# Ordering the layer-0 key rotation on GpSimd against the per-head query and key work

A Trainium2 kernel in raw Bass, reviewed for correctness before it was run.

## The reference

~~~python
import numpy as np
import jax
import jax.numpy as jnp
def _softmax(x, axis=-1):
    return jax.nn.softmax(x, axis=axis)
def _gelu(x):
    return jax.nn.gelu(x, approximate=True)
def _silu(x):
    return jax.nn.silu(x)
def _sigmoid(x):
    return jax.nn.sigmoid(x)
def _layernorm(x, axis=-1, eps=1e-05):
    m = jnp.mean(x, axis=axis, keepdims=True)
    v = jnp.var(x, axis=axis, keepdims=True)
    return (x - m) / jnp.sqrt(v + eps)
def _scatter_add(tgt, idx, src, axis=0):
    return tgt.at[idx].add(src)
def _segment_sum(src, seg, n):
    return jax.ops.segment_sum(src, seg, n)
kernel_name = 'mk_prb_d2_jaxref_r8_5363b2'
def setup_inputs(seed: int=0):
    np.random.seed(seed)
    _w = jnp.asarray
    def _L0_attn_setup():
        import jax, jax.numpy as jnp
        import numpy as np
        B, N, E = (2, 256, 256)
        H, D = (16, 128)
        BASE = 10000.0
        def rope(t, offset=0):
            d = t.shape[-1]
            pos = jnp.arange(t.shape[1], dtype=jnp.float32) + offset
            inv = BASE ** (-jnp.arange(0, d, 2, dtype=jnp.float32) / d)
            ang = pos[:, None] * inv[None, :]
            cos = jnp.cos(ang)[None, :, None, :]
            sin = jnp.sin(ang)[None, :, None, :]
            t1, t2 = (t[..., :d // 2], t[..., d // 2:])
            return jnp.concatenate([t1 * cos - t2 * sin, t2 * cos + t1 * sin], axis=-1)
        key = jax.random.key(seed)
        ks = jax.random.split(key, 6)
        s = lambda k, shape, fan: jax.random.normal(k, shape, jnp.float32) / np.sqrt(fan)
        return {'x': jax.random.normal(ks[0], (B, N, E), jnp.float32), 'Wq': s(ks[1], (H * D, E), E), 'Wkv': s(ks[2], (2 * D, E), E), 'Wkvh': s(ks[3], (2 * H, E), E), 'Wg': s(ks[4], (2 * H, E), E), 'Wout': s(ks[5], (E, H * D), H * D)}
    _L0_attn_in = _L0_attn_setup()
    def _L0_ffn_setup():
        import jax, jax.numpy as jnp
        import numpy as np
        NUM_EXPERTS = 32
        TOP_K = 4
        HIDDEN = 256
        INTER = 96
        key = jax.random.key(seed)
        k1, k2, k3, k4 = jax.random.split(key, 4)
        hidden_states = jax.random.normal(k1, (4, 64, HIDDEN), dtype=jnp.float32)
        gate = jax.random.normal(k2, (HIDDEN, NUM_EXPERTS), dtype=jnp.float32) * 0.02
        gate_up_proj = jax.random.normal(k3, (NUM_EXPERTS, HIDDEN, 2 * INTER), dtype=jnp.float32) * 0.02
        down_proj = jax.random.normal(k4, (NUM_EXPERTS, INTER, HIDDEN), dtype=jnp.float32) * 0.02
        return {'hidden_states': hidden_states, 'gate': gate, 'gate_up_proj': gate_up_proj, 'down_proj': down_proj}
    _L0_ffn_in = _L0_ffn_setup()
    def _L1_attn_setup():
        import jax, jax.numpy as jnp
        import numpy as np
        N_Q, N_KV = (16, 4)
        def _rope(x):
            d = x.shape[-1]
            T = x.shape[-2]
            inv_freq = 1.0 / 10000.0 ** (jnp.arange(d // 2, dtype=jnp.float32) * 2.0 / d)
            emb = jnp.arange(T, dtype=jnp.float32)[:, None] * inv_freq[None, :]
            cos, sin = (jnp.cos(emb), jnp.sin(emb))
            x1, x2 = (x[..., 0::2], x[..., 1::2])
            return jnp.concatenate([x1 * cos - x2 * sin, x1 * sin + x2 * cos], axis=-1)
        key = jax.random.key(seed)
        ks = jax.random.split(key, 5)
        B, T, C = (4, 256, 256)
        g = N_Q // N_KV
        Ckv = C // g
        s = 0.02
        return {'x': jax.random.normal(ks[0], (B, T, C), dtype=jnp.float32), 'Wq': jax.random.normal(ks[1], (C, C), dtype=jnp.float32) * s, 'bq': jnp.zeros((C,), dtype=jnp.float32), 'Wk': jax.random.normal(ks[2], (C, Ckv), dtype=jnp.float32) * s, 'bk': jnp.zeros((Ckv,), dtype=jnp.float32), 'Wv': jax.random.normal(ks[3], (C, Ckv), dtype=jnp.float32) * s, 'bv': jnp.zeros((Ckv,), dtype=jnp.float32), 'Wo': jax.random.normal(ks[4], (Ckv, C), dtype=jnp.float32) * s, 'bo': jnp.zeros((C,), dtype=jnp.float32)}
    _L1_attn_in = _L1_attn_setup()
    def _L1_ffn_setup():
        import jax, jax.numpy as jnp
        import numpy as np
        H = 256
        I = 128
        E = 32
        K = 4
        N_SHARED = 1
        EPS = 1e-06
        def _rmsnorm(x, w, eps=EPS):
            var = jnp.mean(jnp.square(x), axis=-1, keepdims=True)
            return x * jax.lax.rsqrt(var + eps) * w
        def _moe_core(x, gate_w, w13, w2):
            T = x.shape[0]
            N = T * K
            C = 2 * N // E
            logits = jnp.einsum('th,eh->te', x.astype(jnp.float32), gate_w.astype(jnp.float32))
            scores = jax.nn.softmax(logits, axis=-1)
            topk_w, topk_ids = jax.lax.top_k(scores, K)
            topk_w = topk_w / jnp.sum(topk_w, axis=-1, keepdims=True)
            flat_ids = topk_ids.reshape(-1)
            flat_w = topk_w.reshape(-1)
            order = jnp.argsort(flat_ids)
            sorted_eid = flat_ids[order]
            tok = order // K
            counts = jnp.zeros((E,), jnp.int32).at[flat_ids].add(1)
            starts = jnp.cumsum(counts) - counts
            pos = jnp.arange(N) - starts[sorted_eid]
            buf = jnp.zeros((E, C, x.shape[1]), x.dtype).at[sorted_eid, pos].set(x[tok], mode='drop')
            gu = jnp.einsum('ech,ehf->ecf', buf, w13)
            g, u = jnp.split(gu, 2, axis=-1)
            act = jax.nn.silu(g) * u
            eo = jnp.einsum('eci,eih->ech', act, w2)
            out_slots = eo[sorted_eid, pos]
            routed = jnp.zeros_like(x).at[tok].add(out_slots * flat_w[order][:, None])
            return routed
        key = jax.random.key(seed)
        ks = jax.random.split(key, 8)
        s = 1.0 / np.sqrt(H)
        si = 1.0 / np.sqrt(I)
        return {'hidden_states': jax.random.normal(ks[0], (1, 512, H), jnp.float32), 'norm_w': jnp.ones((H,), jnp.float32), 'gate_w': jax.random.normal(ks[1], (E, H), jnp.float32) * s, 'w13': jax.random.normal(ks[2], (E, H, 2 * I), jnp.float32) * s, 'w2': jax.random.normal(ks[3], (E, I, H), jnp.float32) * si, 'shared_gate_w': jax.random.normal(ks[4], (H, I * N_SHARED), jnp.float32) * s, 'shared_up_w': jax.random.normal(ks[5], (H, I * N_SHARED), jnp.float32) * s, 'shared_down_w': jax.random.normal(ks[6], (I * N_SHARED, H), jnp.float32) * si}
    _L1_ffn_in = _L1_ffn_setup()
    _d = {'L0_attn_x': _L0_attn_in['x'], 'L0_attn_Wq': _L0_attn_in['Wq'], 'L0_attn_Wkv': _L0_attn_in['Wkv'], 'L0_attn_Wkvh': _L0_attn_in['Wkvh'], 'L0_attn_Wg': _L0_attn_in['Wg'], 'L0_attn_Wout': _L0_attn_in['Wout'], 'L0_ffn_gate': _L0_ffn_in['gate'], 'L0_ffn_gate_up_proj': _L0_ffn_in['gate_up_proj'], 'L0_ffn_down_proj': _L0_ffn_in['down_proj'], 'L1_attn_Wq': _L1_attn_in['Wq'], 'L1_attn_bq': _L1_attn_in['bq'], 'L1_attn_Wk': _L1_attn_in['Wk'], 'L1_attn_bk': _L1_attn_in['bk'], 'L1_attn_Wv': _L1_attn_in['Wv'], 'L1_attn_bv': _L1_attn_in['bv'], 'L1_attn_Wo': _L1_attn_in['Wo'], 'L1_attn_bo': _L1_attn_in['bo'], 'L1_ffn_norm_w': _L1_ffn_in['norm_w'], 'L1_ffn_gate_w': _L1_ffn_in['gate_w'], 'L1_ffn_w13': _L1_ffn_in['w13'], 'L1_ffn_w2': _L1_ffn_in['w2'], 'L1_ffn_shared_gate_w': _L1_ffn_in['shared_gate_w'], 'L1_ffn_shared_up_w': _L1_ffn_in['shared_up_w'], 'L1_ffn_shared_down_w': _L1_ffn_in['shared_down_w']}
    _x0 = _d['L0_attn_x']
    _d['L0_attn_x'] = jax.random.normal(jax.random.fold_in(jax.random.key(seed), 1), (4, 512, 256), dtype=_x0.dtype)
    del _x0
    return _d
def reference(L0_attn_x, L0_attn_Wq, L0_attn_Wkv, L0_attn_Wkvh, L0_attn_Wg, L0_attn_Wout, L0_ffn_gate, L0_ffn_gate_up_proj, L0_ffn_down_proj, L1_attn_Wq, L1_attn_bq, L1_attn_Wk, L1_attn_bk, L1_attn_Wv, L1_attn_bv, L1_attn_Wo, L1_attn_bo, L1_ffn_norm_w, L1_ffn_gate_w, L1_ffn_w13, L1_ffn_w2, L1_ffn_shared_gate_w, L1_ffn_shared_up_w, L1_ffn_shared_down_w):
    def _L0_attn_ref(x, Wq, Wkv, Wkvh, Wg, Wout):
        import jax, jax.numpy as jnp
        import numpy as np
        B, N, E = (2, 256, 256)
        H, D = (16, 128)
        BASE = 10000.0
        def rope(t, offset=0):
            d = t.shape[-1]
            pos = jnp.arange(t.shape[1], dtype=jnp.float32) + offset
            inv = BASE ** (-jnp.arange(0, d, 2, dtype=jnp.float32) / d)
            ang = pos[:, None] * inv[None, :]
            cos = jnp.cos(ang)[None, :, None, :]
            sin = jnp.sin(ang)[None, :, None, :]
            t1, t2 = (t[..., :d // 2], t[..., d // 2:])
            return jnp.concatenate([t1 * cos - t2 * sin, t2 * cos + t1 * sin], axis=-1)
        b, n, _ = x.shape
        q = (x @ Wq.T).reshape(b, n, H, D)
        kv = x @ Wkv.T
        kv_head = x @ Wkvh.T
        g = x @ Wg.T
        log_f = jnp.concatenate([jnp.zeros((b, 1, 2 * H), jnp.float32), jax.nn.log_sigmoid(g)], axis=1)
        log_f_cumsum = jnp.cumsum(log_f, axis=1)[:, :-1]
        kv_head = kv_head * jnp.exp(log_f_cumsum)
        kv_head = jnp.cumsum(kv_head, axis=1)
        kp, vp = (kv[..., :D], kv[..., D:])
        kh, vh = (kv_head[..., :H], kv_head[..., H:])
        k = jnp.einsum('bnd,bnh->bnhd', kp, kh)
        v = jnp.einsum('bnd,bnh->bnhd', vp, vh)
        q = rope(q)
        k = rope(k)
        scale = 1.0 / np.sqrt(D)
        scores = jnp.einsum('bnhd,bmhd->bhnm', q, k) * scale
        mask = jnp.tril(jnp.ones((n, n), bool))
        scores = jnp.where(mask[None, None], scores, -jnp.inf)
        p = jax.nn.softmax(scores, axis=-1)
        o = jnp.einsum('bhnm,bmhd->bnhd', p, v).reshape(b, n, H * D)
        return o @ Wout.T
    def _L0_ffn_ref(hidden_states, gate, gate_up_proj, down_proj):
        import jax, jax.numpy as jnp
        import numpy as np
        NUM_EXPERTS = 32
        TOP_K = 4
        HIDDEN = 256
        INTER = 96
        batch_size = hidden_states.shape[0]
        x = hidden_states.reshape(-1, HIDDEN)
        num_tokens = x.shape[0]
        router_logits = jnp.einsum('TD,DE->TE', x, gate)
        routing_weights = jax.nn.softmax(router_logits.astype(jnp.float32), axis=-1)
        top_k_weights, top_k_indices = jax.lax.top_k(routing_weights, TOP_K)
        top_k_weights = top_k_weights / top_k_weights.sum(axis=-1, keepdims=True)
        top_k_weights = top_k_weights.astype(x.dtype)
        router_weights = jnp.zeros((num_tokens, NUM_EXPERTS), dtype=x.dtype)
        token_indices = jnp.broadcast_to(jnp.arange(num_tokens)[:, None], top_k_indices.shape)
        router_weights = router_weights.at[token_indices, top_k_indices].set(top_k_weights)
        gate_up = jnp.einsum('TD,EDF->TEF', x, gate_up_proj)
        g, u = jnp.split(gate_up, 2, axis=-1)
        gated = u * jax.nn.silu(g)
        next_states = jnp.einsum('TEF,EFD->TED', gated, down_proj)
        next_states = (next_states * router_weights[..., None]).sum(axis=1)
        return next_states.reshape(batch_size, -1, HIDDEN)
    def _L1_attn_ref(x, Wq, bq, Wk, bk, Wv, bv, Wo, bo):
        import jax, jax.numpy as jnp
        import numpy as np
        N_Q, N_KV = (16, 4)
        def _rope(x):
            d = x.shape[-1]
            T = x.shape[-2]
            inv_freq = 1.0 / 10000.0 ** (jnp.arange(d // 2, dtype=jnp.float32) * 2.0 / d)
            emb = jnp.arange(T, dtype=jnp.float32)[:, None] * inv_freq[None, :]
            cos, sin = (jnp.cos(emb), jnp.sin(emb))
            x1, x2 = (x[..., 0::2], x[..., 1::2])
            return jnp.concatenate([x1 * cos - x2 * sin, x1 * sin + x2 * cos], axis=-1)
        B, T, C = x.shape
        g = N_Q // N_KV
        d = C // N_Q
        q = (x @ Wq + bq).reshape(B, T, N_Q, d).transpose(0, 2, 1, 3)
        k = (x @ Wk + bk).reshape(B, T, N_KV, d).transpose(0, 2, 1, 3)
        v = (x @ Wv + bv).reshape(B, T, N_KV, d).transpose(0, 2, 1, 3)
        q = _rope(q)
        k = _rope(k)
        qg = q.reshape(B, N_KV, g, T, d)
        scores = jnp.einsum('bhgnd,bhsd->bhns', qg, k) * (1.0 / jnp.sqrt(jnp.float32(d)))
        mask = jnp.tril(jnp.ones((T, T), dtype=bool))
        att = jax.nn.softmax(jnp.where(mask, scores, -jnp.inf), axis=-1)
        y = jnp.einsum('bhns,bhsd->bhnd', att, v)
        y = y.transpose(0, 2, 1, 3).reshape(B, T, C // g)
        return y @ Wo + bo
    def _L1_ffn_ref(hidden_states, norm_w, gate_w, w13, w2, shared_gate_w, shared_up_w, shared_down_w):
        import jax, jax.numpy as jnp
        import numpy as np
        H = 256
        I = 128
        E = 32
        K = 4
        N_SHARED = 1
        EPS = 1e-06
        def _rmsnorm(x, w, eps=EPS):
            var = jnp.mean(jnp.square(x), axis=-1, keepdims=True)
            return x * jax.lax.rsqrt(var + eps) * w
        def _moe_core(x, gate_w, w13, w2):
            T = x.shape[0]
            N = T * K
            C = 2 * N // E
            logits = jnp.einsum('th,eh->te', x.astype(jnp.float32), gate_w.astype(jnp.float32))
            scores = jax.nn.softmax(logits, axis=-1)
            topk_w, topk_ids = jax.lax.top_k(scores, K)
            topk_w = topk_w / jnp.sum(topk_w, axis=-1, keepdims=True)
            flat_ids = topk_ids.reshape(-1)
            flat_w = topk_w.reshape(-1)
            order = jnp.argsort(flat_ids)
            sorted_eid = flat_ids[order]
            tok = order // K
            counts = jnp.zeros((E,), jnp.int32).at[flat_ids].add(1)
            starts = jnp.cumsum(counts) - counts
            pos = jnp.arange(N) - starts[sorted_eid]
            buf = jnp.zeros((E, C, x.shape[1]), x.dtype).at[sorted_eid, pos].set(x[tok], mode='drop')
            gu = jnp.einsum('ech,ehf->ecf', buf, w13)
            g, u = jnp.split(gu, 2, axis=-1)
            act = jax.nn.silu(g) * u
            eo = jnp.einsum('eci,eih->ech', act, w2)
            out_slots = eo[sorted_eid, pos]
            routed = jnp.zeros_like(x).at[tok].add(out_slots * flat_w[order][:, None])
            return routed
        B, S, Hd = hidden_states.shape
        residual = hidden_states
        h = _rmsnorm(hidden_states, norm_w)
        x = h.reshape(-1, Hd)
        routed = _moe_core(x, gate_w, w13, w2)
        shared = jax.nn.silu(x @ shared_gate_w) * (x @ shared_up_w) @ shared_down_w
        out = residual + (routed + shared).reshape(B, S, Hd)
        return out
    x = L0_attn_x
    xn = _layernorm(x, axis=-1)
    x = x + _L0_attn_ref(xn, L0_attn_Wq, L0_attn_Wkv, L0_attn_Wkvh, L0_attn_Wg, L0_attn_Wout) + _L0_ffn_ref(xn, L0_ffn_gate, L0_ffn_gate_up_proj, L0_ffn_down_proj)
    xn = _layernorm(x, axis=-1)
    x = x + _L1_attn_ref(xn, L1_attn_Wq, L1_attn_bq, L1_attn_Wk, L1_attn_bk, L1_attn_Wv, L1_attn_bv, L1_attn_Wo, L1_attn_bo) + _L1_ffn_ref(xn, L1_ffn_norm_w, L1_ffn_gate_w, L1_ffn_w13, L1_ffn_w2, L1_ffn_shared_gate_w, L1_ffn_shared_up_w, L1_ffn_shared_down_w)
    return x
_drawn_inputs = setup_inputs
def setup_inputs(seed=0):
    import zlib
    import numpy as np
    out = dict(_drawn_inputs(seed))
    spreads = {'L1_attn_bq': (0.0, 0.8),
     'L1_attn_bk': (0.0, 0.8),
     'L1_attn_bv': (0.0, 0.8),
     'L1_attn_bo': (0.0, 0.341),
     'L1_ffn_norm_w': (1.0, 0.2)}
    factors = {'L0_ffn_gate': 6.02,
     'L0_ffn_gate_up_proj': 6.039,
     'L0_ffn_down_proj': 5.464,
     'L1_attn_Wq': 8.0,
     'L1_attn_Wk': 8.0,
     'L1_attn_Wv': 8.0,
     'L1_attn_Wo': 7.103}
    for name, (base, spread) in spreads.items():
        noise = np.random.default_rng([zlib.crc32(name.encode()), seed]).standard_normal(out[name].shape)
        drawn = base * np.exp(spread * noise) if base else spread * noise
        out[name] = jnp.asarray(drawn.astype(out[name].dtype))
    for name, factor in factors.items():
        out[name] = (out[name] * factor).astype(out[name].dtype)
    return out
~~~

## The kernel before

This version failed with a data race:

~~~text
RaceCondition: Serialization hazard (Pool instruction with Q7 core 4 writing SBUF partitions 64-79 then Pool instruction with Q7 core 0 writing SBUF partitions 64-79): the earlier instruction is Pool instruction #21 and engine Pool is only synchronized with Pool instructions through #18 when the current instruction issues; two Q7 cores both reading, or both writing, the same 16 SBUF partitions at the same time can corrupt data and hang the Pool engine (seen on trn2 hardware). Make the Pool engine wait for the earlier instruction's completion before it issues the current one.
Earlier instruction:
I-557 :  PL TensorTensor wait:S[rope_part_a0]>=3 out=[dt.float32@qT_set:[[1024, 128], [1, 512]]] in=[dt.float32@work_set:[[2048, 128], [1, 512]], dt.float32@work_set+512:[[2048, 128], [1, 512]]] op=AluOpType.add  update:S[q_ready_a0]++1
Current instruction:
I-558 :  PL TensorTensor out=[dt.float32@big_a_set+1319424:[[20480, 64], [1, 512]]] in=[dt.float32@big_b_set+4608:[[8192, 64], [1, 512]], dt.float32@const_set+1193:[[1705, 64], [1, 512]]] op=AluOpType.mult  update:S[kp_ready_r_a0]++1
~~~

Parts that the change does not touch are left out, as marked.

~~~python
from contextlib import ExitStack, contextmanager
import numpy as np
import concourse.bass as bass
import concourse.mybir as mybir
F32 = mybir.dt.float32
F32R = mybir.dt.float32r
BF16 = mybir.dt.bfloat16
I32 = mybir.dt.int32
U32 = mybir.dt.uint32
ALU = mybir.AluOpType
ACT = mybir.ActivationFunctionType
AX = mybir.AxisListType
P = 128
BATCH, SEQ, EMB = 4, 512, 256
TOKENS = BATCH * SEQ
TILES = TOKENS // P
ROWS = SEQ // P
KC = EMB // P
EXPERTS, TOPK = 32, 4
SLOT_TILES = 96
SLOTS = SLOT_TILES * P
USED_TILES = (TOKENS * TOPK + EXPERTS * (P - 1)) // P
UNROLL = 4
STEPS = 8
SCATTERS = [(t, k) for t in range(TILES) for k in range(TOPK)]
EARLY, BETWEEN = 15, 9
CAP1 = 2 * TOKENS * TOPK // EXPERTS
OUT_OF_RANGE = 1 << 16
XW = EMB + 2 * TOPK
EXPERT_AT, DEST_AT = EMB, EMB + TOPK
TRASH_SETS = 8
TRASH = TRASH_SETS * P
PLACES = 16
ZEROS = 16
ZERO_W = SLOT_TILES * XW // ZEROS
LAST_ROW_TILE = CAP1 // P - 1
# ... lines 37 to 40 left out
MASKED = -1e30
PARTS_AT, W_PARTS_AT = 1024, 2 * KC * SEQ
PARTS_W = W_PARTS_AT + 2 * 2 * KC * P
PV0, PKH0, PG0, PGATE0 = 0, D0, D0 + 2 * H0, D0 + 4 * H0
PROJ0 = PGATE0 + EXPERTS
_CONST = dict(ident=P, before=P, upto=P, ones=P, mask=P, iota=EXPERTS, index=1, trash=TRASH_SETS,
# ... lines 47 to 54 left out
CONST_W = sum(_CONST.values())
class Buffers:
    pass
def make_buffers(nc, ctx):
    s = Buffers()
    def sb(name, shape, dt=F32):
        t = ctx.enter_context(nc.sbuf_tensor(name, shape, dt))
# ... lines 62 to 104 left out
    s.ps = [ctx.enter_context(nc.psum_tensor(f"bank{i}", [P, 512], F32)) for i in range(8)]
# ... lines 106 to 121 left out
def signals(nc, tag):
    made = []
    def sem(name):
        made.append(nc.alloc_semaphore(name=f"{name}_{tag}"))
# ... lines 126 to 250 left out
GAIN_AT, PROJ_AT, ROUTE_AT = 0, 4096, 5120
# ... lines 252 to 275 left out
def route_block(nc, s, d):
# ... lines 277 to 303 left out
    COUNT, ENDS, TILE_ROW = small[0:EXPERTS, 0:P], small[:, P:P + 2 * EXPERTS], small[:, 2 * P:2 * P + SLOT_TILES]
# ... lines 305 to 310 left out
    UP_BANK, V_BANK, Q_BANK, KA_BANK, KB_BANK, GATE_BANK = s.ps[2:8]
    DOWN_BANKS = (RANK, small)
# ... lines 313 to 510 left out
                    link(ins)
                    ins = v.tensor_tensor(pair[k // 2], onehot[k - 1], onehot[k], ALU.add)
                    if k == TOPK - 1:
                        link(ins)
            v.tensor_tensor(many, pair[0], pair[1], ALU.add).then_inc(many_ready, 1)
            v.tensor_scalar(s.xn[:, :, EXPERT_AT:DEST_AT], argf[:, :, 0:TOPK], float(1 + EXPERTS), None,
                            ALU.add).then_inc(tagged, 1)
            take(0)
            dve.wait_ge(counted, 1)
            rows = COUNT[:, :]
            link(v.tensor_scalar(ntile_i, rows, float(CAP1), float(P - 1), ALU.min, ALU.add))
            link(v.tensor_scalar(ntile_i, ntile_i, 7, None, ALU.arith_shift_right))
            v.tensor_copy(ntile, ntile_i).then_inc(ntile_ready, 1)
            dve.wait_ge(weights_exp, 1)
            link(v.tensor_reduce(rowsum, shifted_top, AX.X, ALU.add))
            link(v.reciprocal(rowsum, rowsum))
            v.tensor_tensor(s.weight[:], shifted_top, rowsum.unsqueeze(2).to_broadcast([P, TILES, TOPK]), ALU.mult)
            dve.wait_ge(ranked, 1)
            link(v.tensor_scalar(over, te(RANK[:, :]), float(CAP1), float(OUT_OF_RANGE), ALU.is_ge, ALU.mult))
            dve.wait_ge(ends_done, 1)
            link(v.tensor_scalar(offset, ENDS[:, 0:EXPERTS], float(P), None, ALU.mult))
            link(v.tensor_scalar(ended, ENDS[:, 1:EXPERTS + 1], s.c("index"), None, ALU.is_le))
            link(v.tensor_reduce(tile_col, ended, AX.X, ALU.add))
            v.tensor_scalar(tile_col, tile_col, float(EXPERTS - 1), None, ALU.min).then_inc(col_ready, 1)
            dve.wait_ge(ranked, 1)
            link(v.scalar_tensor_tensor(out=rd, in0=te(RANK[:, :]), scalar=float(CAP1 - 1), in1=over_tiles(offset),
                                        op0=ALU.min, op1=ALU.add))
            link(v.tensor_tensor(rd, rd, over, ALU.add))
            for k in range(TOPK):
                ins = v.tensor_tensor(picked[k], onehot[k], rd, ALU.mult)
            link(ins)
            for k in range(TOPK):
                ins = v.tensor_reduce(slot_f[:, k * TILES:(k + 1) * TILES], picked[k], AX.X, ALU.add)
            link(ins)
            slots = slot_f.rearrange("p (k t) -> p k t", k=TOPK)
            v.tensor_copy(s.slot_w[:], slots).then_inc(slots_done, 1)
            kept = kept_weight(s)
            v.scalar_tensor_tensor(out=kept[:], in0=slot_f.rearrange("p (k t) -> p t k", k=TOPK),
                                   scalar=float(OUT_OF_RANGE), in1=s.weight[:], op0=ALU.is_lt, op1=ALU.mult)
            dve.wait_ge(row_done, 1)
            offset_of = picked[0].rearrange("p t e -> p (t e)")[0:EXPERTS, 0:EXPERTS]
            v.scalar_tensor_tensor(out=offset_of, in0=ENDS[0:EXPERTS, 0:EXPERTS], scalar=0.0,
                                   in1=s.c("ident")[0:EXPERTS, 0:EXPERTS], op0=ALU.add, op1=ALU.mult,
                                   accum_out=s.place_f[0:EXPERTS, 0:1]).then_inc(place_found, 1)
            dve.wait_ge(place_found, 1)
            v.tensor_scalar(s.last_tile[0:EXPERTS, :], s.place_f[0:EXPERTS, 0:1], float(LAST_ROW_TILE),
                            float(USED_TILES - 1), ALU.add, ALU.min)
            link(v.tensor_scalar(s.tile_tag[:], TILE_ROW[:, :], float(1 + EXPERTS), None, ALU.add))
            v.tensor_copy(s.tile_expert[:], TILE_ROW[0:1, :]).then_inc(row_read, 1)
            factors = (over, many, rowsum.unsqueeze(2).to_broadcast([P, TILES, EXPERTS]))
            dve.wait_ge(logits_exp, 1)
            for b in range(1, BATCH):
                hidden(b - 1)
                take(b)
                add_down(b - 1)
                if b > 1:
                    dve.wait_ge(dropped, b - 1)
                v.tensor_tensor(s.logits[:], s.logits[:], factors[b - 1], ALU.mult).then_inc(dropped, 1)
            hidden(BATCH - 1)
            add_down(BATCH - 1)
            attention.vector(dve)
            experts.vector(dve)
SCATTER_FROM, ROPE_KEY_FROM = 8, 1
KEY_SCRATCH = 8192
def route0(nc, s, d, sem, xs_zeroed):
    n, ng = TILES * EXPERTS, TILES * 2 * H0
    free = [[48 * 256 + ZERO_W, 56 * 256], [56 * 256 + KC * P, 80 * 256]]
    def scratch(width=n):
        area = next(a for a in free if a[0] + width <= a[1])
        area[0] += width
        return s.big_a[:, area[0] - width:area[0]]
    def te(a):
        return a.rearrange("p (t e) -> p t e", t=TILES)
    def tk(a):
        return a.rearrange("p (t k) -> p t k", t=TILES)
    def over_experts(a):
        return a.unsqueeze(2).to_broadcast([P, TILES, EXPERTS])
    def over_tiles(a):
        return a.unsqueeze(1).to_broadcast([P, TILES, EXPERTS])
    top, arg, argf = tk(scratch(TILES * 8)), tk(scratch(TILES * 8).bitcast(U32)), tk(scratch(TILES * 8))
    slot_f = scratch(TOPK * TILES)
    onehot = [te(scratch()) for _ in range(TOPK)]
    picked = [te(scratch()) for _ in range(TOPK)]
    pair = picked[0:2]
    rd = te(scratch())
    many = scratch(n // 2).bitcast(BF16).rearrange("p (t e) -> p t e", t=TILES)
    shifted_top = tk(scratch(TOPK * TILES))
    rowsum = scratch(TILES)
    ntile_i, ntile = scratch(P).bitcast(I32)[0:EXPERTS, :], scratch(P)[0:EXPERTS, :]
    offset, ended = scratch(EXPERTS), scratch(EXPERTS)
    tile_col = scratch(1)
    mag, logf, soft, cum = onehot
    kg = s.big_a[:, PROJ_AT:PROJ_AT + TILES * 4 * H0].rearrange("p (t n) -> p t n", t=TILES)
    proj, gate = kg[:, :, 0:2 * H0], kg[:, :, 2 * H0:4 * H0]
    khT = s.probs[0:H0, :, :].rearrange("p a n -> p (a n)")[:, 0:TOKENS]
    wk = key_weights(s)
    key_a, key_b = (s.big_a[:, KEY_SCRATCH + i * SEQ:KEY_SCRATCH + (i + 1) * SEQ] for i in range(2))
    SUMS, KEY_BANKS, TURN_BANKS = (s.ps[4], s.ps[5]), (s.ps[2], s.ps[3]), (s.ps[0], s.ps[1], s.ps[4], s.ps[5])
    RANK = small = s.ps[5]
    COUNT, ENDS, TILE_ROW = small[0:EXPERTS, 0:P], small[:, P:P + 2 * EXPERTS], small[:, 2 * P:2 * P + SLOT_TILES]
    row_read, dlink, top_ready, weights_exp, many_ready, counted, ranked = map(
        sem, ("row_read", "dlink", "top", "weights_exp", "many", "counted", "ranked"))
    ntile_ready, ends_done, col_ready, row_done, slots_done, tagged = map(
        sem, ("ntile", "ends", "col", "row", "slots", "tagged"))
    logf_ready, soft_ready, summed, exp_ready, gained, kh_ready, kh_turned, khT_ready, kh_out = map(
        sem, ("logf", "soft", "summed", "expcum", "gained", "kh", "kh_turned", "khT", "kh_out"))
    alink, kp_done, kp_out, kp_ready = map(sem, ("alink", "kp_done", "kp_out", "kp_ready"))
    ahead = Buffers()
    def sync(sp):
        sp.wait_ge(khT_ready, 4)
        sp.dma_start(d["khT"], khT).then_inc(kh_out, 16)
        sp.wait_ge(kh_out, 16)
    def rope_key(pool, b, step):
        h = D0 // 2
        cos, sin = s.c("cos0"), s.c("sin0")
        kp = s.kpT[:, b * SEQ:(b + 1) * SEQ]
        if step == 0:
            pool.wait_ge(kp_out, b + 1)
            ins = nc.gpsimd.tensor_tensor(key_a, kp, cos, ALU.mult)
        elif step == 1:
            ins = nc.gpsimd.tensor_tensor(key_b[h:, :], kp[0:h, :], sin[0:h, :], ALU.mult)
        elif step == 2:
            ins = nc.gpsimd.tensor_tensor(key_b[0:h, :], kp[h:, :], sin[h:, :], ALU.mult)
        else:
            ins = nc.gpsimd.tensor_tensor(kp, key_a, key_b, ALU.add)
        ins.then_inc(kp_ready, 1)
        pool.wait_ge(kp_ready, 4 * b + step + 1)
    def gpsimd(pool):
        for step in range(4):
            rope_key(pool, 0, step)
    def gpsimd_in(pool, u):
        if ROPE_KEY_FROM <= u < ROPE_KEY_FROM + 4 * (BATCH - 1):
            rope_key(pool, 1 + (u - ROPE_KEY_FROM) // 4, (u - ROPE_KEY_FROM) % 4)
        if u == SCATTER_FROM:
            pool.wait_ge(xs_zeroed, 16 * ZEROS)
            pool.wait_ge(tagged, 1)
            pool.wait_ge(slots_done, 1)
    def scalar_gains(act):
        a = nc.scalar.activation
        act.wait_ge(logf_ready, 1)
        link = Link(act, alink)
        link(a(mag, mag, ACT.Exp))
        a(soft, mag, ACT.Ln, bias=1.0).then_inc(soft_ready, 1)
    def key_out(act, b):
        act.wait_ge(kp_done, b + 1)
        nc.scalar.activation(s.kpT[:, b * SEQ:(b + 1) * SEQ], KEY_BANKS[b % 2][:, :], ACT.Copy).then_inc(kp_out, 1)
    def scalar_keys(act):
        a = nc.scalar.activation
        key_out(act, 1)
        act.wait_ge(summed, 1)
        a(cum, te(SUMS[0][:, :]), ACT.Exp).then_inc(exp_ready, 1)
        act.wait_ge(summed, 2)
        a(s.kh[:], te(SUMS[1][:, :]), ACT.Copy).then_inc(kh_ready, 1)
        for c in range(4):
            act.wait_ge(kh_turned, c + 1)
            a(khT[:, c * 512:(c + 1) * 512], TURN_BANKS[c][0:H0, :], ACT.Copy, scale=D0 ** -0.5).then_inc(khT_ready, 1)
        for b in range(2, BATCH):
            key_out(act, b)
    def scalar_in(act, u):
        if u == 1:
            act.wait_ge(top_ready, 1)
            nc.scalar.activation(shifted_top, shifted_top, ACT.Exp).then_inc(weights_exp, 1)
    def tensor(pe):
        def key(b):
            if b >= 2:
                pe.wait_ge(kp_out, b - 1)
            for k in range(KC):
                mm = nc.tensor.matmul(KEY_BANKS[b % 2][:, :], wk[:, k, :], s.xnT[:, k, b * SEQ:(b + 1) * SEQ],
                                      start=k == 0, stop=k == KC - 1)
            mm.then_inc(kp_done, 1)
        def running_sum(step, tri):
            flat = logf.rearrange("p t h -> p (t h)")
            nc.tensor.matmul(SUMS[step][:, :], s.c(tri), flat, start=True, stop=False)
            for b in range(BATCH):
                for j in range(1, ROWS):
                    w, at = 2 * H0, b * ROWS * 2 * H0
                    mm = nc.tensor.matmul(SUMS[step][:, at + j * w:at + ROWS * w], s.c("ones"),
                                          flat[:, at:at + (ROWS - j) * w], start=False,
                                          stop=b == BATCH - 1 and j == ROWS - 1)
            mm.then_inc(summed, 1)
        key(0)
        key(1)
        pe.wait_ge(logf_ready, 2)
        running_sum(0, "before")
        key(2)
        pe.wait_ge(gained, 1)
        running_sum(1, "upto")
        pe.wait_ge(kh_ready, 1)
        for c in range(4):
            for i in range(4):
                mm = nc.tensor.transpose(TURN_BANKS[c][0:H0, i * P:(i + 1) * P], s.kh[:, 4 * c + i, 0:H0], s.c("ident"))
            mm.then_inc(kh_turned, 1)
        key(3)
    def tensor_in(pe, u):
        if u == 3:
            pe.wait_ge(many_ready, 1)
            for t in range(TILES):
                mm = nc.tensor.matmul(COUNT[:, :], many[:, t, :], s.onesb[:], start=t == 0, stop=t == TILES - 1)
            mm.then_inc(counted, 1)
        elif u == 4:
            pe.wait_ge(ntile_ready, 1)
            nc.tensor.matmul(ENDS[:, :], ntile, s.c("before")[0:EXPERTS, 0:2 * EXPERTS],
                             start=True, stop=True).then_inc(ends_done, 1)
        elif u == 5:
            pe.wait_ge(col_ready, 1)
            nc.tensor.matmul(TILE_ROW[:, :], tile_col[0:SLOT_TILES, :].to_broadcast([SLOT_TILES, P]),
                             s.c("ident")[0:SLOT_TILES, 0:SLOT_TILES], start=True, stop=True).then_inc(row_done, 1)
        elif u == 6:
            pe.wait_ge(row_read, 1)
            flat = many.rearrange("p t e -> p (t e)")
            nc.tensor.matmul(RANK[:, :], s.beforeb[:], flat, start=True, stop=False)
            for j in range(1, TILES):
                mm = nc.tensor.matmul(RANK[:, j * EXPERTS:], s.onesb[:], flat[:, 0:n - j * EXPERTS],
                                      start=False, stop=j == TILES - 1)
            mm.then_inc(ranked, 1)
    def vector(dve, low_of_x):
        link = Link(dve, dlink)
        v = nc.vector
        def pick():
            for t in range(TILES):
                ins = v.max_index(arg[:, t, :], top[:, t, :], s.logits[:, t, :])
            link(ins)
        def first_choices():
            v.tensor_tensor(shifted_top, top[:, :, 0:TOPK], top[:, :, 0:1].to_broadcast([P, TILES, TOPK]),
                            ALU.subtract).then_inc(top_ready, 1)
            link(v.tensor_copy(argf, arg))
            v.tensor_scalar(s.xn[:, :, EXPERT_AT:DEST_AT], argf[:, :, 0:TOPK], 1.0, None, ALU.add).then_inc(tagged, 1)
            dve.wait_ge(summed, 2)
            choices(0)
        def choices(k):
            for i in (k, k + 1):
                ins = v.tensor_tensor(onehot[i], over_tiles(s.c("iota")), over_experts(argf[:, :, i]), ALU.is_equal)
            link(ins)
            link(v.tensor_tensor(pair[k // 2], onehot[k], onehot[k + 1], ALU.add))
        def all_choices():
            v.tensor_tensor(many, pair[0], pair[1], ALU.add).then_inc(many_ready, 1)
        def tiles_of_experts():
            dve.wait_ge(counted, 1)
            link(v.tensor_scalar(ntile_i, COUNT[:, :], float(P - 1), None, ALU.add))
            link(v.tensor_scalar(ntile_i, ntile_i, 7, None, ALU.arith_shift_right))
            v.tensor_copy(ntile, ntile_i).then_inc(ntile_ready, 1)
            dve.wait_ge(weights_exp, 1)
            link(v.tensor_reduce(rowsum, shifted_top, AX.X, ALU.add))
            link(v.reciprocal(rowsum, rowsum))
            v.tensor_tensor(s.weight[:], shifted_top, rowsum.unsqueeze(2).to_broadcast([P, TILES, TOPK]), ALU.mult)
        def experts_of_tiles():
            dve.wait_ge(ends_done, 1)
            link(v.tensor_scalar(offset, ENDS[:, 0:EXPERTS], float(P), None, ALU.mult))
            link(v.tensor_scalar(ended, ENDS[:, 1:EXPERTS + 1], s.c("index"), None, ALU.is_le))
            link(v.tensor_reduce(tile_col, ended, AX.X, ALU.add))
            v.tensor_scalar(tile_col, tile_col, float(EXPERTS - 1), None, ALU.min).then_inc(col_ready, 1)
        def tile_rows():
            dve.wait_ge(row_done, 1)
            link(v.tensor_scalar(s.tile_tag[:], TILE_ROW[:, :], 1.0, None, ALU.add))
            v.tensor_copy(s.tile_expert[:], TILE_ROW[0:1, :]).then_inc(row_read, 1)
        def ranks():
            dve.wait_ge(ranked, 1)
            link(v.tensor_tensor(rd, te(RANK[:, :]), over_tiles(offset), ALU.add))
            for k in range(TOPK):
                ins = v.tensor_tensor(picked[k], onehot[k], rd, ALU.mult)
            link(ins)
        def slots():
            for k in range(TOPK):
# ... lines 774 to 792 left out
        v.tensor_tensor(logf, proj, cum, ALU.mult).then_inc(gained, 1)
        pick()
        return choose
    ahead.sync, ahead.gpsimd, ahead.gpsimd_in = sync, gpsimd, gpsimd_in
    ahead.scalar_gains, ahead.key_out, ahead.scalar_keys, ahead.scalar_in = scalar_gains, key_out, scalar_keys, scalar_in
    ahead.tensor, ahead.tensor_in, ahead.vector = tensor, tensor_in, vector
    ahead.kp_done, ahead.kp_out, ahead.slots_done = kp_done, kp_out, slots_done
    return ahead
def kept_weight(s):
    return s.slot_r.bitcast(F32).rearrange("p k t -> p (k t)").rearrange("p (t k) -> p t k", k=TOPK)
def scatter_tile(nc, s, d, layer, t, scattered, choices=range(TOPK)):
    slot = s.slot_r if layer == 0 else s.slot_w
    for k in choices:
        nc.gpsimd.indirect_dma_start(
            out=d["xs"], out_offset=bass.IndirectOffsetOnAxis(ap=slot[:, k, t:t + 1], axis=0),
            in_=s.xn[:, t, :], in_offset=None, bounds_check=SLOTS - 1, oob_is_err=False,
        ).then_inc(scattered[k], 16)
ROW_AT = [0, P, 3 * P, 6 * P]
COL_AT = [0, 4 * P, 7 * P, 9 * P]
SCORE_BANK = [(1, 384), (2, 0), (1, 0), (0, 0)]
ORDER = (3, 2, 0, 1)
BANK_FULL = {3: 1, 2: 3, 0: 3, 1: 4}
TURN_BANK = [(3, 0), (4, 0), (5, 0), (4, 384)]
ORDER0 = (1, 3, 2, 0)
SCORED0 = {1: 1, 3: 2, 2: 4, 0: 4}
MAXED0 = {1: 1, 3: 2, 2: 4, 0: 4}
FREED0 = {1: 1, 3: 2, 2: 4}
TURN_BANK0 = [(3, 0), (4, 0), (2, 256), (4, 384)]
TURN_ORDER = (0, 1, 3, 2)
TURNED0 = {0: 1, 1: 3, 3: 3, 2: 4}
QUERY_AFTER = {2: 0, 4: 1, 6: 2, 7: 3, 9: 4, 10: 5}
QUERY_TERMS = [(k, wp, xp) for k in range(KC) for wp, xp in ((0, 0), (0, 1), (1, 0))]
LAST_BANKS = (5, 3, 4, 0)
def attention0(nc, s, d, sem, rows, extra, joined=None, ahead=None):
    NU = len(rows) * H0
    combining = extra == "combine"
    act_rows = (3, 2) if combining else ()
    dve_rows = [i for i in reversed(range(ROWS)) if i not in act_rows]
    x_high = [s.parts[:, i * KC * SEQ:(i + 1) * KC * SEQ].rearrange("p (k n) -> p k n", k=KC) for i in range(len(rows))]
    x_low = [s.xlow[:, :, b * SEQ:(b + 1) * SEQ] for b in rows]
    w_parts = [s.parts[:, W_PARTS_AT + i * 2 * KC * P:W_PARTS_AT + (i + 1) * 2 * KC * P].rearrange(
        "p (j k n) -> p j k n", j=2, k=KC) for i in range(2)]
    added = []
    for u in range(NU):
        if combining:
            added += [("row", u // 2, 2 * (u % 2)), ("row", u // 2, 2 * (u % 2) + 1)]
        if u >= H0 and u % 4 == 3:
            added.append(("out", u // H0 - 1, u % H0 // 4))
    added += [("out", len(rows) - 1, i) for i in range(ROWS)]
    added_at = {x: n + 1 for n, x in enumerate(added)}
    def tile_of(x):
        return x[1] if x[0] == "row" else rows[x[1]] * ROWS + x[2]
    def added_before(x):
        n = added_at[x] - 1
        return max([m + 1 for m in range(n) if tile_of(added[m]) == tile_of(x)], default=0)
    xhigh, xlow, whigh, wlow = map(sem, ("xhigh", "xlow", "whigh", "wlow"))
    q_done, rope_part, q_ready, k_ready = map(sem, ("q_done", "rope_part", "q_ready", "k_ready"))
    scored, maxed, exped, rsum_ready, prob_ready = map(sem, ("scored", "maxed", "exped", "rsum", "prob"))
    turned, out_a, weighted, o_ready = map(sem, ("turned", "outa", "weighted", "o_ready"))
    prob_act = sem("prob_act")
    wout_done, x_added = map(sem, ("wout_done", "x_added"))
    w_in = [sem(f"wq_in{i}") for i in range(2)]
    kh_in = [sem(f"kh_in{i}") for i in range(2)]
    gathered = [sem(f"gathered{i}") for i in range(UNROLL)]
    gu_in, stat, aggr = map(sem, ("gu_in", "stat", "aggr"))
    parts = Buffers()
    def sync(sp):
        wq = d["wq0"].rearrange("(h k p) n -> p h k n", k=KC, p=P)
        if ahead:
            for u in range(2):
                sp.dma_start(s.wq[:, u], wq[:, u]).then_inc(w_in[u], 16)
            ahead.sync(sp)
        for u in range(NU):
            bi, h, par = u // H0, u % H0, u % 2
            if u >= 2:
                sp.wait_ge(wlow, u - 1)
            if u >= 2 or not ahead:
                sp.dma_start(s.wq[:, par], wq[:, h]).then_inc(w_in[par], 16)
            if u >= 2:
                sp.wait_ge(k_ready, u - 1)
            elif joined and u == 0:
                sp.wait_ge(joined.out_ready, USED_TILES)
            b = rows[bi]
            sp.dma_start(s.khb[:, par], d["khT"][h:h + 1, b * SEQ:(b + 1) * SEQ].to_broadcast([P, SEQ])
                         ).then_inc(kh_in[par], 16)
            if combining:
                if u == 0:
                    for j in range(len(joined.y_out)):
                        sp.wait_ge(joined.y_out[j], joined.landed[j])
                t = u // 2
                for k in (2 * (u % 2), 2 * (u % 2) + 1):
                    if t:
                        sp.wait_ge(x_added, added_at["row", t - 1, k])
                    at = TRASH + k * TOKENS + t * P
                    sp.dma_start(s.gath[0][:, k], d["yk"][at:at + P, :]).then_inc(gathered[k], 16)
        if extra == "scatter":
            sp.wait_ge(q_done, NU)
            sp.wait_ge(wout_done, ROWS * (len(rows) - 1))
            sp.dma_start(s.gu0, d["gu0"].rearrange("(k p) n -> p k n", p=P)).then_inc(gu_in, 16)
            sp.wait_ge(gu_in, 16)
    def gpsimd(pool):
        def split_low(u):
            par = u % 2
            pool.wait_ge(whigh, u + 1)
            if u >= 2:
                pool.wait_ge(q_done, u - 1)
            nc.gpsimd.tensor_tensor(w_parts[1][:, par], s.wq[:, par], w_parts[0][:, par].bitcast(F32),
                                    ALU.subtract).then_inc(wlow, 1)
        if ahead:
            ahead.gpsimd(pool)
        if joined:
            pool.wait_ge(wlow, 2)
        else:
            split_low(0)
            split_low(1)
        for u in range(NU):
            b, par = rows[u // H0], u % 2
            pool.wait_ge(kh_in[par], 16 * (u // 2 + 1))
            if u >= 2:
                pool.wait_ge(scored, ROWS * (u - 1))
            nc.gpsimd.tensor_tensor(s.kT[:, par], s.kpT[:, b * SEQ:(b + 1) * SEQ], s.khb[:, par],
                                    ALU.mult).then_inc(k_ready, 1)
            if 1 <= u < NU - 1:
                split_low(u + 1)
            pool.wait_ge(rope_part, u + 1)
            if joined and u == 0:
                for j in range(len(joined.y_out)):
                    pool.wait_ge(joined.y_out[j], joined.landed[j])
            nc.gpsimd.tensor_tensor(s.qT[:, par], s.rope_a, s.rope_b, ALU.add).then_inc(q_ready, 1)
            if ahead:
                ahead.gpsimd_in(pool, u)
                per, first = NU - SCATTER_FROM, max(0, u - SCATTER_FROM)
                for t, k in SCATTERS[len(SCATTERS) * first // per:
                                     len(SCATTERS) * (first + (u >= SCATTER_FROM)) // per]:
                    scatter_tile(nc, s, d, 0, t, gathered, (k,))
        if not combining:
            for k in range(TOPK):
                pool.wait_ge(gathered[k], 16 * TILES)
    def tensor(pe):
        def query_waits(u):
            pe.wait_ge(whigh, u + 1)
            pe.wait_ge(wlow, u + 1)
            pe.wait_ge(xhigh, u // H0 + 1)
            pe.wait_ge(xlow, u // H0 + 1)
            if u:
                pe.wait_ge(rope_part, u)
        def query_term(u, n):
            k, wp, xp = QUERY_TERMS[n]
            bi, last = u // H0, n == len(QUERY_TERMS) - 1
            mm = nc.tensor.matmul(s.ps[6][:, :], w_parts[wp][:, u % 2, k, :], (x_high, x_low)[xp][bi][:, k, :],
                                  start=n == 0, stop=last)
            if last:
                mm.then_inc(q_done, 1)
        def scores(u):
            par = u % 2
            pe.wait_ge(q_ready, u + 1)
            pe.wait_ge(k_ready, u + 1)
            for i in ORDER0:
                if u and i in FREED0:
                    pe.wait_ge(exped, ROWS * (u - 1) + FREED0[i])
                if u >= 2 and i == 1:
                    pe.wait_ge(out_a, ROWS * (u - 1))
                bank, at = SCORE_BANK[i]
                w = (i + 1) * P
                nc.tensor.matmul(s.ps[bank][:, at:at + w], s.qT[:, par, i * P:(i + 1) * P], s.kT[:, par, 0:w],
                                 start=True, stop=False)
                nc.tensor.matmul(s.ps[bank][:, at + w - P:at + w], s.identb[:], s.maskb[:],
                                 start=False, stop=True).then_inc(scored, 1)
        def turn_and_query(u, ahead):
            par, n = u % 2, 0
            pe.wait_ge(prob_ready, len(dve_rows) * (u + 1))
            if act_rows:
                pe.wait_ge(prob_act, len(act_rows) * (u + 1))
            if u:
                pe.wait_ge(out_a, ROWS * u)
            for j in TURN_ORDER:
                bank, at = TURN_BANK0[j]
                if j == 2 and u + 1 < NU:
                    pe.wait_ge(exped, ROWS * (u + 1) + 1)
                for i in range(j, ROWS):
                    mm = nc.tensor.transpose(s.ps[bank][:, at + (i - j) * P:at + (i - j + 1) * P],
                                             s.probs[:, par, ROW_AT[i] + j * P:ROW_AT[i] + (j + 1) * P], s.c("ident"))
                    if i == ROWS - 1:
                        mm.then_inc(turned, 1)
                    n += 1
                    if ahead < NU and n in QUERY_AFTER:
                        if QUERY_AFTER[n] == 0:
                            query_waits(ahead)
                        query_term(ahead, QUERY_AFTER[n])
        def values(u):
            if u:
                pe.wait_ge(o_ready, u)
            for n, j in enumerate(TURN_ORDER):
                w = (ROWS - j) * P
                pe.wait_ge(out_a, ROWS * u + n + 1)
                mm = nc.tensor.matmul(s.ps[7][:, j * P:], s.vp[:, rows[u // H0] * ROWS + j, :],
                                      s.probsT[:, COL_AT[j]:COL_AT[j] + w], start=n == 0, stop=n == ROWS - 1)
            mm.then_inc(weighted, 1)
        def project(bi, i, heads, bank):
            for h in heads:
                mm = nc.tensor.matmul(s.ps[bank][:, 0:EMB], s.oT[bi][:, h, i * P:(i + 1) * P], s.wout[:, h, :],
                                      start=h == 0, stop=h == H0 - 1)
            if H0 - 1 in heads:
                mm.then_inc(wout_done, 1)
        def project_quarter(u):
            bi, i, q = u // H0 - 1, u % H0 // 4, u % 4
            pe.wait_ge(o_ready, H0 * bi + 4 * q + 4)
            if q == 0 and i:
                pe.wait_ge(x_added, added_at["out", bi, i - 1])
            elif q == 0 and bi:
                pe.wait_ge(x_added, added_at["out", bi - 1, ROWS - 1])
            project(bi, i, range(4 * q, 4 * q + 4), 5)
        if joined:
            pe.wait_ge(joined.out_ready, USED_TILES)
        if ahead:
            ahead.tensor(pe)
        for u in range(2):
            query_waits(u)
            for n in range(len(QUERY_TERMS)):
                query_term(u, n)
        if ahead:
            pe.wait_ge(ahead.kp_out, BATCH)
        for u in range(NU):
            scores(u)
            if u == 0:
                query_waits(2)
                for n in range(len(QUERY_TERMS)):
                    query_term(2, n)
                continue
            turn_and_query(u - 1, u + 2)
            if u >= H0:
                if ahead and u == H0:
                    pe.wait_ge(ahead.slots_done, 1)
                project_quarter(u)
            values(u - 1)
            if ahead:
                ahead.tensor_in(pe, u)
        bi = len(rows) - 1
        turn_and_query(NU - 1, NU)
        if bi:
            pe.wait_ge(x_added, added_at["out", bi - 1, ROWS - 1])
        pe.wait_ge(o_ready, NU - 1)
        project(bi, 0, range(H0 - 1), LAST_BANKS[0])
        values(NU - 1)
        pe.wait_ge(out_a, ROWS * NU)
        pe.wait_ge(exped, ROWS * NU)
        for i in range(1, ROWS):
            project(bi, i, range(H0 - 1), LAST_BANKS[i])
            if i == 1:
                pe.wait_ge(o_ready, NU)
                project(bi, 0, (H0 - 1,), LAST_BANKS[0])
            project(bi, i, (H0 - 1,), LAST_BANKS[i])
    def vector(dve):
        v = nc.vector
        def low_of_x(bi):
            dve.wait_ge(xhigh, bi + 1)
            b = rows[bi]
            v.tensor_tensor(x_low[bi], s.xnT[:, :, b * SEQ:(b + 1) * SEQ], x_high[bi].bitcast(F32),
                            ALU.subtract).then_inc(xlow, 1)
        def rotate(u):
            dve.wait_ge(q_done, u + 1)
            if u:
                dve.wait_ge(q_ready, u)
            rope0(nc, s, s.ps[6]).then_inc(rope_part, 1)
        def maxima(u):
# ... lines 1058 to 1228 left out
def expert(nc, s, d, layer, sem, attention=None):
    inter = I0 if layer == 0 else I1
    gu, dn = (s.gu0, s.dn0) if layer == 0 else (s.gu1, s.dn1)
    W = 2 * inter
# ... lines 1233 to 1237 left out
    HELD_OUT = len(outs)
# ... lines 1239 to 1241 left out
    LAG, DOWN_CHUNKS = (8, 8) if layer == 0 else (2, 0)
# ... lines 1243 to 1245 left out
    HELD = LAG + 2 if layer == 0 else 2
    LAG_END, CATCH_UP = (2, 12) if layer == 0 else (2, 1)
# ... lines 1248 to 1250 left out
    LAST_LAG, IN_FLIGHT = 7, HELD_OUT - (1 if layer else 3)
# ... lines 1252 to 1259 left out
    N = USED_TILES
# ... lines 1261 to 1589 left out
def attention1(nc, s, d, sem, joined):
    NU = BATCH * H1
# ... lines 1592 to 1597 left out
    SUM_BANK, HEAD_BANK = s.ps[7], s.ps[6]
# ... lines 1599 to 1799 left out
DROPPED_BANKS = (4, 5, 6, 7, 0, 1, 2, 3)
def combine1(nc, s, d, sem, joined):
# ... lines 1802 to 1805 left out
    PAIRS, ADDS = TILES // 2, 2 * TOPK + 1
# ... lines 1807 to 1867 left out
TAIL_OUT = (6, 9)
# ... lines 1869 to 1875 left out
def constants():
# ... lines 1877 to 1892 left out
    put("cos0", np.tile(np.cos(ang), (2, 1)))
# ... lines 1894 to 1897 left out
    rotate1 = [np.tile(np.concatenate(rows), (H1, 1)) for rows in (
# ... lines 1899 to 1953 left out
def kernel(**inputs):
# ... lines 1955 to 1958 left out
    d = {name: nc.dram_tensor(f"in_{name}", a.shape, mybir.dt.float32, kind="ExternalInput").ap()
         for name, a in arrays.items()}
    for name, shape in dict(khT=(H0, TOKENS), stack1=(BATCH, 3, P, 2, SEQ), xs=(SLOTS, XW),
                             yk=(TRASH + TOPK * TOKENS, EMB), last=(USED_TILES, EMB)).items():
        d[name] = nc.dram_tensor(f"{name}_dram", shape, mybir.dt.float32).ap()
    d["out"] = nc.dram_tensor("out", (TOKENS, EMB), mybir.dt.float32, kind="ExternalOutput").ap()
# ... lines 1965 to 1968 left out
~~~

## The change

The keys of batches 1 to 3 are rotated on GpSimd in quarter steps, one per head unit, inside the layer-0 attention loop. Two of the four steps move data between the lower and upper 64 partitions, so the Q7 cores must not still be working on an earlier Pool instruction. The query semaphore `q_ready` is passed to `gpsimd_in`. Pool waits there for its own latest query addition before it issues each rotation step.

~~~diff
--- before.py
+++ after.py
@@ -637,10 +637,11 @@
         pool.wait_ge(kp_ready, 4 * b + step + 1)
     def gpsimd(pool):
         for step in range(4):
             rope_key(pool, 0, step)
-    def gpsimd_in(pool, u):
+    def gpsimd_in(pool, u, q_ready):
         if ROPE_KEY_FROM <= u < ROPE_KEY_FROM + 4 * (BATCH - 1):
+            pool.wait_ge(q_ready, u + 1)
             rope_key(pool, 1 + (u - ROPE_KEY_FROM) // 4, (u - ROPE_KEY_FROM) % 4)
         if u == SCATTER_FROM:
             pool.wait_ge(xs_zeroed, 16 * ZEROS)
             pool.wait_ge(tagged, 1)
@@ -919,9 +920,9 @@
                 for j in range(len(joined.y_out)):
                     pool.wait_ge(joined.y_out[j], joined.landed[j])
             nc.gpsimd.tensor_tensor(s.qT[:, par], s.rope_a, s.rope_b, ALU.add).then_inc(q_ready, 1)
             if ahead:
-                ahead.gpsimd_in(pool, u)
+                ahead.gpsimd_in(pool, u, q_ready)
                 per, first = NU - SCATTER_FROM, max(0, u - SCATTER_FROM)
                 for t, k in SCATTERS[len(SCATTERS) * first // per:
                                      len(SCATTERS) * (first + (u >= SCATTER_FROM)) // per]:
                     scatter_tile(nc, s, d, 0, t, gathered, (k,))
~~~

## The check

The check is the build for the chip, then a run in the instruction-level simulator with its race detector on. The run must end, and the outputs must be finite and agree with the reference within bounds. The ways it can end:

A. it passes
B. a data race: two accesses to the same memory (SBUF, PSUM or DRAM) that nothing orders, a PSUM bank conflict among them
C. a semaphore race: a wait that different increments can meet, or an increment or clear that is not ordered with a wait and can change what the wait sees
D. deadlock or hang: instructions wait on each other for ever, whether the build finds the cycle, the simulator stops, or the run times out
E. NaN or inf turns up in an output or on the way
F. wrong values: finite, but they differ from the reference by more than the check allows
G. a read of memory that was never written or still holds another tile's data, or an access out of bounds
H. the build refuses the kernel: no space, an operand or instruction that the hardware rules do not allow, or a check of the builder such as low-precision accumulation
I. the chip stops the program with an error

## The review, before the run

**The reported hazard.** In `rope_key`, step 1 writes `key_b[h:, :]` from `kp[0:h, :]` and step 2 does the reverse. Cores 0-3 therefore touch the partitions of cores 4-7. The Trainium skill's GPSIMD page says that consecutive Pool instructions do not hold the eight cores together and that a semaphore wait is needed where one reads partitions that a different core wrote in the preceding one.

Pool order at u=2 is the `kT` product, `split_low(3)`, the `qT` addition, then step 1. Counting back from #21 for the `qT` addition, #19 is the product and #20 the split. #18 is rotation step 0 at u=1, which is the "through #18" in the message.

**Does the new wait cover all three?** `pool.wait_ge(q_ready, u + 1)` can only be met by the `qT` addition of unit u, since that line alone increments `q_ready`, once per trip. At u=2 the value 3 means #21 is complete. An instruction completes only when all eight cores have finished it, and each core works in order. So #19 and #20 are covered as well.

**The other direction.** `rope_key` ends with `pool.wait_ge(kp_ready, 4 * b + step + 1)`. The counts are 1-4 for b=0, 5-8 for u=1..4, 9-12 for u=5..8 and 13-16 for u=9..12. One increment precedes each wait, so no later Pool instruction overlaps a cross-partition step. Step 3 reads `key_b` only after both halves are complete.

**The start.** The four b=0 steps run before the loop. Step 0 stays within its partitions, and its wait closes everything before step 1.

**Scatters between rotations.** From u=8, two or three indirect DMAs are issued per unit. The rotations at u=9..12 come after them, behind a later `kT` product, split and `qT` addition. The wait on that last addition also covers the Pool-side work queued earlier. The DMAs at u=8..12 themselves follow a `kp_ready` wait. From u=13 they follow `qT` directly, which this change does not alter.

**Deadlock.** The added wait is on an instruction that Pool has already issued behind `rope_part`, so it adds no dependency on another engine. Step 0 for b needs `kp_out >= b + 1`. ACT produces those in `key_out`, and PE waits for all four before unit 0. Pool at u=8 waits for `slots_done`, whose last PE input is the rank matmul at u=6. The DVE placement of `slots` is not visible.

**Semaphore races.** `q_ready` is monotonic with one producer. The extra waiter uses a value that exactly one increment reaches.

**Buffers.** `kpT` columns for b=1..3 are rotated in place while the `kT` product reads b=0. The first `x_high` layout allows two rows, so NU is 32 and b=1 is first read at u=16, after its rotation ended at u=4. b=2 and b=3 finish at u=8 and u=12. The scratch is `big_a` columns 8192-9215. It misses `kg` (4096-5119) and the routing areas (from 13872). The placement of `oT`, `wout` and the key weights is not shown. If something placed there is written before u=12 it would race.

**PSUM.** `KEY_BANKS` are reused by `key(2)` and `key(3)` after `kp_out` 1 and 2. Bank 5 passes from count to ends to row to rank through `ntile_ready`, `col_ready` and `row_read`, then to the projection after `slots_done`. The change touches none of this.

**Interface.** The signature and the only visible call both gained `q_ready`, which is in scope in `gpsimd`.

**Numerics.** Rotating `kp` before multiplying by the per-position scalar `kh` is exact algebra. The sign of the second half depends on `sin0`, whose definition is not shown.

**Least trusted place.** Everything after unit 2 of the first attention, since the earlier run stopped there. Within that, the lifetime of the key scratch and the mix of scatters with rotation at u=8..12 deserve the least trust.

Chances: A 67%, B 14%, C 2%, D 4%, E 1%, F 7%, G 2%, H 2%, I 1%.

Forecast: A

## The result

The version failed with a data race.

~~~text
RaceCondition: Serialization hazard (Pool instruction with Q7 core 4 reading SBUF partitions 64-79 then Pool instruction with Q7 core 0 reading SBUF partitions 64-79): the earlier instruction completes at semaphore $151 >= 32 and engine Pool has only waited for $151 >= 0 when the current instruction issues; two Q7 cores both reading, or both writing, the same 16 SBUF partitions at the same time can corrupt data and hang the Pool engine (seen on trn2 hardware). Make the Pool engine wait for the earlier instruction's completion before it issues the current one.
Earlier instruction:
I-658 :  PL DMACopy out=[dt.float32@xs_dram_set:[[264, 12288], [1, 264]]] in=[dt.float32@xn_set+264:[[4224, 128], [1, 264]], dt.int32@slot_r_set+1:[[64, 128], [1, 1]], R[Pool_val_12287_656]] queue=qPoolDynamic mode=Copy oob_is_err=False cce_op=AluOpType.bypass single_packet=False ant_dge_precooked=False  update:S[gathered0_a0]+=16
Current instruction:
I-688 :  PL TensorTensor wait:S[q_ready_a0]>=12 out=[dt.float32@big_a_set+8704:[[20480, 64], [1, 512]]] in=[dt.float32@big_b_set+529920:[[8192, 64], [1, 512]], dt.float32@const_set+110313:[[1705, 64], [1, 512]]] op=AluOpType.mult  update:S[kp_ready_r_a0]++1
~~~

## The repair

A later version passed the same check. Against the failing version:

~~~diff
--- before.py
+++ after.py
@@ -633,21 +633,23 @@
             ins = nc.gpsimd.tensor_tensor(key_b[0:h, :], kp[h:, :], sin[h:, :], ALU.mult)
         else:
             ins = nc.gpsimd.tensor_tensor(kp, key_a, key_b, ALU.add)
         ins.then_inc(kp_ready, 1)
         pool.wait_ge(kp_ready, 4 * b + step + 1)
     def gpsimd(pool):
         for step in range(4):
             rope_key(pool, 0, step)
     def gpsimd_in(pool, u, q_ready):
-        if ROPE_KEY_FROM <= u < ROPE_KEY_FROM + 4 * (BATCH - 1):
+        if ROPE_KEY_FROM <= u < ROPE_KEY_FROM + 2 * (BATCH - 1):
             pool.wait_ge(q_ready, u + 1)
-            rope_key(pool, 1 + (u - ROPE_KEY_FROM) // 4, (u - ROPE_KEY_FROM) % 4)
+            for step in range(2):
+                half = (u - ROPE_KEY_FROM) % 2
+                rope_key(pool, 1 + (u - ROPE_KEY_FROM) // 2, 2 * half + step)
         if u == SCATTER_FROM:
             pool.wait_ge(xs_zeroed, 16 * ZEROS)
             pool.wait_ge(tagged, 1)
             pool.wait_ge(slots_done, 1)
     def scalar_gains(act):
         a = nc.scalar.activation
         act.wait_ge(logf_ready, 1)
         link = Link(act, alink)
         link(a(mag, mag, ACT.Exp))
~~~

## Why

**Which trip fails.** The current instruction waits for `S[q_ready_a0]>=12`. The added line `pool.wait_ge(q_ready, u + 1)` therefore places it at u=11. There `(u - ROPE_KEY_FROM) % 4` is 2 and the batch is 1 + 10 // 4 = 3.

The operands agree. `big_a_set+8704` is `key_b` (8192 + 512) from partition 0. The `big_b_set` offset 529920 is 64 rows of 8192 plus 5632, which is 1024 columns past the b=1 operand (4608) of the first failure. So this is step 2 of b=3: `key_b[0:h, :]` from `kp[h:, :]`. It covers 64 partitions, and the message has core 0 reading partitions 64-79.

**Which scatter is still open.** The earlier instruction reads `xn_set+264`, which is one XW (256 + 8), so t=1. The index is `slot_r_set+1` and the semaphore is `gathered0`, so k=0. That is entry 4 of `SCATTERS`, the second increment on `gathered[0]`, hence `>= 32`.

With NU=32 the slices are entries 0-1 at u=8, 2-4 at u=9 and 5-7 at u=10. Entry 4 is issued at u=9, two trips before the rotation step.

**Why the checker sees no order.** `scatter_tile` signals completion only through `.then_inc(scattered[k], 16)`, where `scattered` is `gathered`. In `gpsimd`, Pool waits on those semaphores only after the unit loop, in `pool.wait_ge(gathered[k], 16 * TILES)`. At u=11 it has waited for 0 of the 32, as the message says.

The `q_ready` wait proves that the compute instructions up to the latest `qT` addition are complete. The checker does not take it as completion of a DMA queued before that addition.

**Why step 2 at u=11 and not step 1 at u=10.** The rule in the message concerns two cores both reading or both writing. In the first failure, step 1 had core 0 writing partitions 64-79, so its input is read from partition 0 up. The scatter has core 4 reading 64-79, which step 1 only writes. Step 2 reads there. The step 2 of b=1 and b=2 ran at u=3 and u=7, before any scatter. This explanation is inferred from the two messages.

**What the change did cure.** The first hazard, step 1 at u=2 behind the `qT` addition, is gone: the run reached u=11. The `q_ready` wait was right but, to the checker, covered only Pool compute.

**The repair.** The new bound `ROPE_KEY_FROM + 2 * (BATCH - 1)` limits rotation to u=1..6. The lines with `for step in range(2)`, `half` and the new `rope_key` arguments fit two steps into each unit: b=1 at u=1-2, b=2 at u=3-4, b=3 at u=5-6.

The last step, and its wait on `kp_ready` 16, falls at u=6, before the first scatter at `SCATTER_FROM = 8`. No cross-partition step then runs with a scatter outstanding. The visible Pool compute that follows in the loop works on full-height tiles, where each core stays on its own partitions.

This removes the overlap itself and does not merely silence the check. The retained `q_ready` wait still guards the first step of each unit, and the wait inside `rope_key` guards the second. The `kp_ready` targets are unchanged, because the steps keep their order.

**What is not settled.** Several scatters had been issued and not waited for at u=11. The message names one and does not say why it was chosen. Making Pool wait on the issued `gathered` counts before the rotation, as the message suggests, was not run.

## On a chip

The tool message says that two Q7 cores reading the same 16 partitions at once can corrupt data and hang the Pool engine, and that this was seen on trn2. Whether it would happen here is not settled: the Trainium skill's TensorE page calls GpSimd strictly first-in first-out per Q7 core, and core 4 had finished a later `qT` addition, which suggests its scatter read was over. Nothing shown says whether a DMA's reads of SBUF follow that queue, so the harm rests on the tool message alone.

## The review in hindsight

The review reached the right place and closed it wrongly. It listed "the mix of scatters with rotation at u=8..12" among the least trusted places, yet forecast A.

The step that went wrong is: "The wait on that last addition also covers the Pool-side work queued earlier." It carried the argument used for compute instructions over to indirect DMAs without checking how a DMA signals completion.

The code shows the difference. `scatter_tile` ends in `.then_inc(scattered[k], 16)`, and in `gpsimd` the only wait on `gathered` stands after the loop, `pool.wait_ge(gathered[k], 16 * TILES)`. Counting `SCATTERS` gives eight scatters issued and not waited for at u=11, where step 2 of b=3 makes core 0 read partitions 64-79.

The review was right that the `q_ready` wait covers the product, the split and the `qT` addition. It was also right that the added wait brings in no dependency on another engine; the run stopped on a race, not a hang.

## What to carry to other kernels

When a Pool instruction reads or writes partitions that belong to another Q7 core, list every earlier Pool instruction still open, DMAs issued from GpSimd included. A wait on a later compute instruction's semaphore did not satisfy the race detector for an indirect DMA; its message names that DMA's own completion semaphore. Where that wait would come too late, schedule the cross-partition work to finish before the first such DMA, which is the form that passed here. After curing one reported pair, walk the remaining trips of the loop for other kinds of instruction that meet the same hazard.
